# Test-time weight update, tree-routed leaf feed-forward layers, and softmax attention

A Trainium2 kernel in raw Bass, and a series of changes to it. Each change is traced through the code, then its result is given.

The kernel gathers embeddings, normalises them, accumulates gradients over 32 token tiles and applies one `adamw` step to its weights. The updated network and the node scores then give each token a leaf in each of three trees, and the pool queue scatters the token rows into `sorted_z` by leaf. A loop over 72 pairs of 128-row pages loads `z_d`, transposes it on the tensor engine, applies the leaf's two layers with weights that the vector engine copies into `w_d`, and stores `o_d` into `sorted_o`. Gathers bring the results back as queries, keys and values for a pipelined attention loop. Each engine runs its own queue, and counting semaphores such as `zst_ps`, `hid_ps`, `o_ready` and `o_stored` order writers and readers of the rotating slots.

## The inputs

The reference program's inputs, by name, type and shape:

~~~text
x: int32 [32, 128]
L0_tok_embeddings: float32 [50257, 256]
L0_attn_Wk: float32 [256, 256]
L0_attn_bk: float32 [256]
L0_attn_Wq: float32 [256, 256]
L0_attn_bq: float32 [256]
L0_attn_Wv: float32 [256, 256]
L0_attn_bv: float32 [256]
L0_attn_Wlr: float32 [256, 1]
L0_attn_blr: float32 [1]
L0_attn_W1: float32 [256, 256]
L0_attn_b1: float32 [256]
L0_attn_W2: float32 [256, 256]
L0_attn_b2: float32 [256]
L0_ffn_q_node_w: float32 [15, 256]
L0_ffn_q_node_b: float32 [15]
L0_ffn_q_w1: float32 [16, 256, 64]
L0_ffn_q_b1: float32 [16, 64]
L0_ffn_q_w2: float32 [16, 64, 256]
L0_ffn_q_b2: float32 [16, 256]
L0_ffn_k_node_w: float32 [15, 256]
L0_ffn_k_node_b: float32 [15]
L0_ffn_k_w1: float32 [16, 256, 64]
L0_ffn_k_b1: float32 [16, 64]
L0_ffn_k_w2: float32 [16, 64, 256]
L0_ffn_k_b2: float32 [16, 256]
L0_ffn_v_node_w: float32 [15, 256]
L0_ffn_v_node_b: float32 [15]
L0_ffn_v_w1: float32 [16, 256, 64]
L0_ffn_v_b1: float32 [16, 64]
L0_ffn_v_w2: float32 [16, 64, 256]
L0_ffn_v_b2: float32 [16, 256]
~~~

## The kernel

This version passes the check below. Parts that the changes do not touch are left out, as marked.

~~~python
from contextlib import ExitStack
import numpy as np
import concourse.bass as bass
from concourse import mybir
F32 = mybir.dt.float32
BF16 = mybir.dt.bfloat16
I32 = mybir.dt.int32
ALU = mybir.AluOpType
ACT = mybir.ActivationFunctionType
AX = mybir.AxisListType
P = 128
NSEQ, SEQ, D = 32, 128, 256
NTOK = NSEQ * SEQ
NT = NTOK // P
DC = D // P
NTREE, NLEAF, NNODE, HID = 3, 16, 15, 64
NL = NTREE * NLEAF
NN = NTREE * NNODE
ST = 48
NS = NTREE * ST
U = 4
SEG = HID * 2 + 1
TSEG = NLEAF * SEG
PAIRS = NS // 2
TP = ST // 2
SD = 8
DS = SD // 2
WS = 3
TC = 4
CH = TC * P
NCH = NTOK // CH
EPS = 1e-5
LR, WD, ADAM_EPS, MAX_ALR = 0.01, 0.01, 1e-8, 0.1
ATT_SCALE = 1.0 / 16.0
R_C1, R_BK, R_BV, R_B2, R_NODE, R_END = 0, 256, 512, 769, 1025, 1025 + NN
C_B2, C_B1, C_BQ, C_BK = 0, 2, 4, 6
def pipelined(eng, n, body, lead=0, lag=3, unroll=U, first=0):
    first, turns = max(first, -(-lag // unroll)), (n - lead) // unroll
    for t in range(-lead, first * unroll):
        body(t, t % unroll, t // unroll, lambda a: 0 <= a < n)
    with eng.Fori(first, turns) as g:
        for k in range(unroll):
            body(g * unroll + k, k, g, lambda a: True)
    for t in range(turns * unroll, n + lag):
        body(t, t % unroll, t // unroll, lambda a: 0 <= a < n)
def wait_count(eng, sem, count):
    if isinstance(count, int):
        if count > 0:
            eng.wait_ge(sem, count)
    else:
        eng.wait_ge(sem, count)
def wait_apart(eng, sem, count, spare):
    wait_count(eng, sem, count)
    if not isinstance(count, int):
        eng.memset(spare, 0.0)
def tower(nc, x_t, emb, wk, wk_t, wq, wv, w1, w2, w2_t, rows, cols, node_w, ffn_w1, ffn_w2a, ffn_w2b, ffn_b2, ffn_b2v, out):
    with ExitStack() as ctx:
        def sb(name, shape, dt=F32):
            return ctx.enter_context(nc.sbuf_tensor(name, shape, dt))
        def sem(name):
            return ctx.enter_context(nc.semaphore(name))
        sorted_z = [nc.dram_tensor(f"sorted_z{r}", (ST * P, D), F32).ap() for r in range(NTREE)]
        sorted_o = [nc.dram_tensor(f"sorted_o{r}", (ST * P, D), F32).ap() for r in range(NTREE)]
# ... lines 64 to 88 left out
        nbias = sb("nbias", [P, U])
        sloti = sb("sloti", [P, NT, NTREE], I32)
        page_i = sb("page_i", [NL, 2], I32)
        leafmap = sb("leafmap", [1, NS], I32)
        tab = sb("tab", [P, 3 * NL * SEG])
        tab3 = tab[:, :].rearrange("p (s m) -> p s m", s=3)
        esc = tab[:, 0:NL * SEG]
        zeros = tab[:, 0:NL * HID]
        weights = sb("weights", [P, 16 * D])
        w_ak = weights[:, 0:4 * D].rearrange("p (c n) -> p c n", c=DC)
        w_v = sb("w_v", [P, DC, D + 1])
        w_q = weights[:, 6 * D:8 * D].rearrange("p (c n) -> p c n", c=DC)
        w_1 = weights[:, 8 * D:10 * D].rearrange("p (c n) -> p c n", c=DC)
        w_2 = weights[:, 10 * D:12 * D].rearrange("p (c n) -> p c n", c=DC)
        w_2t = weights[:, 12 * D:14 * D].rearrange("p (c n) -> p c n", c=DC)
        w_kt = weights[:, 14 * D:16 * D].rearrange("p (c n) -> p c n", c=DC)
        bk3 = sb("bk3", [P, DC, 3])
        scr = tab[:, NL * SEG:3 * NL * SEG]
        w2a_tab, w2b_tab = scr[:, 0:NL * SEG], scr[:, NL * SEG:2 * NL * SEG]
        b2_01 = big[:, 0, :]
        b2_2 = scr.rearrange("p (s m) -> p s m", s=2)[:, :, 0:TSEG]
        at = [0]
        def cut(n, slots, src=scr):
            a = at[0]
            at[0] += n * slots
            return src[:, a:a + n * slots].rearrange("p (s n) -> p s n", s=slots)
        z_a, zt_a = cut(D, 4), cut(D, 2)
        h1_a, d_a, u1_a, s1_a, h1t_a = cut(D, 4), cut(D, 2), cut(D, 2), cut(D, 2), cut(D, 2)
        d1_a, s2_a, u2_a = cut(D, 4), cut(D, 2), cut(D, 2)
        w2tmp, d2_a, dh1_a, w1tmp = cut(D, 1), cut(D, 1), cut(D, 1), cut(D, 1)
        dp_a, da2_a, da2t_a, da1_a = cut(D, 4), cut(D, 4), cut(D, 2), cut(D, 2)
        acc_a = cut(2 * D, 1)[:, 0, :]
        assert at[0] <= 48 * D
        g1_sb = z_a[:, 0:2, :]
        gb1_row = d_a[0:1, 0, :]
        den_u = h1_a[:, 0:2, :]
        rec_u = z_a[:, 2:4, :]
        gb_sb = u1_a[:, 0, 0:4]
        gbd = u1_a[:, 0, 4:8]
        gbr = u1_a[:, 0, 8:12]
        at[0] = TSEG
        uq_b, h1q_b, ret_b = cut(CH, 2), cut(CH, 2), cut(CH, 2)
        z2_b = cut(D, TC)
        assert at[0] <= NL * SEG
        at[0] = NL * SEG + TSEG
        z2t_b = cut(D, TC)
        branch = cut(TC * NN, 1)[:, 0, :].bitcast(BF16).rearrange("p (g n e) -> p g n e", n=NNODE, e=2)
        l2 = cut(TC * NTREE * 2, 1)[:, 0, :].bitcast(BF16).rearrange("p (g n) -> p g n", n=4)
        l3 = cut(TC * NTREE * 4, 1)[:, 0, :].bitcast(BF16).rearrange("p (g n) -> p g n", n=8)
        ohsum = cut(NL // 2, 1)[:, 0, :].bitcast(BF16)
        before = cut(NL // 2, 1)[:, 0, :].bitcast(BF16)
        onehot_all = cut(NT * NL // 2, 1)[:, 0, :].bitcast(BF16).rearrange("p (t n) -> p t n", n=NL)
        rank_b = cut(TC * NL, 1)[:, 0, :].rearrange("p (t n) -> p t n", n=NL)
        place = cut(TC * NL, 1)[:, 0, :].rearrange("p (t n) -> p t n", n=NL)
        rows_b = cut(3 * NL, 1)[:, 0, :]
        slotf = cut(TC * NTREE, 1)[:, 0, :].rearrange("p (t r) -> p t r", r=NTREE)
        same48, tri48 = (cut(P, 1)[0:NL, 0, :] for _ in range(2))
        eye128 = cut(NL, 1)[0:NL, 0, :]
        leaf_no, leaf_row = (cut(NTREE, 1)[0:NL, 0, :] for _ in range(2))
        jdx, ended, owner = (cut(ST, 1)[0:NL, 0, :] for _ in range(3))
        diag = cut(3 * NL, 1)[0:NL, 0, :].rearrange("p (i n) -> p i n", n=NL)
        pg = cut(9, 1)[0:NL, 0, :]
        pg_off, pg_had, pg_move, pg_has, pg_new, pg_start, pg_offn, pg_end, pg_any = (pg[:, i:i + 1] for i in range(9))
        assert at[0] <= 2 * NL * SEG
        at[0] = 0
        z_d, o_d = cut(D, SD, weights), cut(D, SD, weights)
        zt_d = row_area[:, 0:4 * D].rearrange("p (s n) -> p s n", s=2)
        ht_d = w_v[:, :, :].rearrange("p c n -> p (c n)")[:, 0:4 * P].rearrange("p (s n) -> p s n", s=4)
        w_d = sb("w_d", [P, 2 * WS, 3 * SEG])
        at[0] = 0
        qk_e, qkt_e = cut(2 * D, U, esc), cut(2 * D, 2, esc)
        v_all, o_e = scr[:, 0:NT * D].rearrange("p (t d) -> p t d", d=D), cut(D, U, esc)
        p_e, pt_e = cut(P, U, esc), cut(P, 2, esc)
        mx_e, nm_e, sum_e, rec_e = cut(1, 4, esc), cut(1, 4, esc), cut(1, 4, esc), cut(1, 4, esc)
        ps = ctx.enter_context(nc.psum_tensor("ps", [P, 8, 512], F32))
# ... lines 164 to 199 left out
        score_ps, branch_ready, l2_ready, l3_ready = sem("score_ps"), sem("branch_ready"), sem("l2_ready"), sem("l3_ready")
        oh_ready, rank_ps, rank_kept = sem("oh_ready"), sem("rank_ps"), sem("rank_kept")
        ohsum_ready, before_ready = sem("ohsum_ready"), sem("before_ready")
        pageconst, pageconst_ready, pages_zero = sem("pageconst"), sem("pageconst_ready"), sem("pages_zero")
        cast_ready, shift_ready, has_ready, pages_ready = sem("cast_ready"), sem("shift_ready"), sem("has_ready"), sem("pages_ready")
        start_ps, offn_ready, move_ready, diag_ready = sem("start_ps"), sem("offn_ready"), sem("move_ready"), sem("diag_ready")
        end_ready, any_ready, ended_ready, owner_ready = sem("end_ready"), sem("any_ready"), sem("ended_ready"), sem("owner_ready")
        off_ready, had_ready, rows_ps, rows_kept = sem("off_ready"), sem("had_ready"), sem("rows_ps"), sem("rows_kept")
        inew_ready = sem("inew_ready")
        place_ready, slotf_ready, slot_ready = sem("place_ready"), sem("slotf_ready"), sem("slot_ready")
        nbias_ready, owner_ps, map_ready = sem("nbias_ready"), sem("owner_ps"), sem("map_ready")
        z_scattered = [sem(f"z_scattered{r}") for r in range(NTREE)]
        w1tab_ready = sem("w1tab_ready")
        w2tab_ready = [sem(f"w2tab_ready{r}") for r in range(NTREE)]
        zs_ready = [sem(f"zs_ready{k}") for k in range(U)]
        wd_ready = sem("wd_ready")
        zst_ps, zst_ready, hid_ps, hid_ready = sem("zst_ps"), sem("zst_ready"), sem("hid_ps"), sem("hid_ready")
        o_ps, o_ready = sem("o_ps"), sem("o_ready")
        o_stored = [sem(f"o_stored{k}") for k in range(U)]
        q_gathered, k_gathered = sem("q_gathered"), sem("k_gathered")
        v_gathered = [sem(f"v_gathered{k}") for k in range(U)]
        qk_ready = [sem(f"qk_ready{k}") for k in range(U)]
        qkt_ps, qkt_ready, att_ps = sem("qkt_ps"), sem("qkt_ready"), sem("att_ps")
        mx_ready, nm_ready, p_ready, pt_ps = sem("mx_ready"), sem("nm_ready"), sem("p_ready"), sem("pt_ps")
        pt_ready, pv_ps, rec_ready, out_ready = sem("pt_ready"), sem("pv_ps"), sem("rec_ready"), sem("out_ready")
        out_stored = [sem(f"out_stored{k}") for k in range(U)]
        FIRST_LOADS, WLOADS = 4, 6
        ZFILL = NS * P * D // (P * NL * HID)
        out_v = out.rearrange("s t d -> t s d")
        def chunked(w):
            return w.rearrange("(c p) n -> p c n", p=P)
        def leaves_of(i):
            return nc.values_load_multi_w_load_instructions(
                leafmap[0:1, 2 * i:2 * i + 4], engines=(mybir.EngineType.DVE,), min_val=0, max_val=NLEAF - 1)[1]
        def stats_upto(t):
            return max(t - U + 2, 1) if isinstance(t, int) else t - U + 2
        LAG = 3
        block = ctx.enter_context(nc.Block())
        @block.sync
        def _(sp):
            sp.dma_start(xidx[:, :], x_t).then_inc(x_ready, 16)
            for dst, src in ((w_kt, chunked(wk_t)), (w_1, chunked(w1)), (colsb[:, :], cols), (rowsf[:, :], rows)):
                sp.dma_start(dst, src).then_inc(first_ready, 16)
            for dst, src in ((w_ak[:, :, D:2 * D], chunked(wk)),
                             (w_v[:, :, :], chunked(wv)), (w_q, chunked(wq)), (w_2, chunked(w2)), (w_2t, chunked(w2_t)),
                             (nodew[:, :, :], chunked(node_w))):
                sp.dma_start(dst, src).then_inc(w_ready, 16)
            for k in range(U):
                sp.wait_ge(emb_ready[k], 16 * NT // U)
            sp.wait_ge(zf_ready, 1)
            for r in range(NTREE):
                fill = sorted_z[r].rearrange("(a p b) d -> a p (b d)", p=P, b=NL * HID // D)
                for a in range(ZFILL // NTREE):
                    sp.dma_start(fill[a], zeros).then_inc(z_filled, 16)
            sp.wait_ge(z_filled, 16 * ZFILL)
            sp.dma_start(esc, ffn_w1).then_inc(w1tab_ready, 16)
            sp.wait_ge(upd_ready, 2)
            def load_w2(r):
                a, b = r * TSEG, (r + 1) * TSEG
                sp.dma_start(w2a_tab[:, a:b], ffn_w2a[:, a:b]).then_inc(w2tab_ready[r], 16)
                sp.dma_start(w2b_tab[:, a:b], ffn_w2b[:, a:b]).then_inc(w2tab_ready[r], 16)
            load_w2(0)
            sp.wait_ge(a1q_ps, DC * NCH)
            sp.wait_ge(h1q_ready, DC * NCH)
            sp.dma_start(b2_01, ffn_b2.to_broadcast([P, 2 * NLEAF * D])).then_inc(b2_ready, 16)
            def load_qk(t, k):
                sp.dma_start(qk_e[:, k, :].rearrange("p (s o d) -> p s o d", s=2, o=1),
                             qk_all[:, :, bass.ds(t, 1), :]).then_inc(qk_ready[k], 16)
            def first_qk():
                sp.wait_ge(q_gathered, 16 * NT)
                sp.wait_ge(k_gathered, 16 * NT)
                sp.wait_ge(wd_ready, NS)
                for t in range(U):
                    load_qk(t, t)
            def load(i):
                r, n, j = i // TP, i % TP, i % DS
                if i >= DS:
                    sp.wait_ge(zst_ps, i - DS + 1)
                sp.dma_start(z_d[:, 2 * j:2 * j + 2, :],
                             sorted_z[r][n * 2 * P:(n + 1) * 2 * P, :].rearrange("(s p) d -> p s d", p=P)
                             ).then_inc(zs_ready[j], 16)
            sp.wait_ge(map_ready, 1)
            sp.wait_ge(slot_ready, NCH)
            sp.wait_ge(z2_kept, NCH)
            for i in range(PAIRS):
                if i % TP == 0:
                    sp.wait_ge(z_scattered[i // TP], 16 * NT)
                load(i)
                if i == DS:
                    load_w2(1)
                if i == 2 * DS:
                    load_w2(2)
                if i == TP + DS:
                    sp.wait_ge(wd_ready, ST)
                    sp.dma_start(b2_2, ffn_b2v.to_broadcast([P, 2 * TSEG]).rearrange("p (s m) -> p s m", s=2)
                                 ).then_inc(b2v_ready, 16)
            first_qk()
            def e_body(t, k, g, ok):
                if ok(t) and not (isinstance(t, int) and t < U):
                    wait_count(sp, qkt_ps, t - U + 1)
                    load_qk(t, k)
                s = t - E_LAG
                if ok(s):
                    sk = (k - E_LAG) % U
                    wait_count(sp, out_ready, s + 1)
                    sp.dma_start(out_v[:, bass.ds(s, 1), :], o_e[:, sk:sk + 1, :]).then_inc(out_stored[sk], 16)
            E_LAG = 8
            pipelined(sp, NT, e_body, lag=E_LAG)
            for k in range(U):
                sp.wait_ge(out_stored[k], 16 * (NT // U))
        @block.gpsimd
        def _(pool):
            pool.wait_ge(x_ready, 16)
            def gather_embedding(t):
                k = t % U
                if t >= U:
                    pool.wait_ge(emb_ready[k], 16 * (t // U))
                pool.indirect_dma_start(out=h_all[:, t, :], out_offset=None, in_=emb,
                                        in_offset=bass.IndirectOffsetOnAxis(ap=xidx[:, t:t + 1], axis=0)
                                        ).then_inc(emb_ready[k], 16)
            for t in range(U):
                gather_embedding(t)
            pool.memset(ident[:, :], 0.0).then_inc(id_zero, 1)
            pool.memset(ones[:, :], 1.0).then_inc(id_zero, 1)
            pool.memset(onesb[:, :], 1.0).then_inc(id_zero, 1)
            pool.memset(split[:, :], -1.0).then_inc(id_zero, 1)
            pool.wait_ge(id_zero, 4)
            pool.affine_select(out=ident[:, :], in_=ident[:, :], compare_op=ALU.not_equal, fill=1.0, base=0,
                               pattern=[[-1, P]], channel_multiplier=1).then_inc(const_ready, 1)
            pool.affine_select(out=tri[:, :], in_=onesb[:, :], compare_op=ALU.is_gt, fill=0.0, base=0,
                               pattern=[[1, P]], channel_multiplier=-1).then_inc(const_ready, 1)
            pool.memset(mhalf[:, :], -0.5).then_inc(const_ready, 1)
            pool.affine_select(out=split[:, :], in_=split[:, :], compare_op=ALU.is_ge, fill=0.0, base=-1,
# ... lines 333 to 369 left out
            def const(ins):
                counted[0] += 1
                ins.then_inc(pageconst, 1)
                pool.wait_ge(pageconst, counted[0])
# ... lines 374 to 390 left out
            def places(b):
                def row(i):
                    return rows_b[:, i * NL:(i + 1) * NL].unsqueeze(1).to_broadcast([P, TC, NL])
                pool.wait_ge(inew_ready, b + 1)
                steps = ((row(2), ALU.mult), (row(0), ALU.add), (rank_b, ALU.add),
                         (onehot_all[:, b * TC:(b + 1) * TC, :], ALU.mult))
                for i, (y, op) in enumerate(steps):
                    pool.tensor_tensor(place, place, y, op).then_inc(place_ready, 1)
                    pool.wait_ge(place_ready, len(steps) * b + i + 1)
            def scatter(r, b):
                for t in range(b * TC, (b + 1) * TC):
                    pool.indirect_dma_start(out=sorted_z[r], out_offset=bass.IndirectOffsetOnAxis(ap=sloti[:, t, r:r + 1], axis=0),
                                            in_=z2_all[:, t, :], in_offset=None).then_inc(z_scattered[r], 16)
            pool.wait_ge(z_filled, 16 * ZFILL)
            for c in range(1, NCH + 4):
# ... lines 406 to 417 left out
            for r in range(NTREE):
                for k in range(U):
                    pool.wait_ge(o_stored[k], 16 * (r + 1) * ST // SD)
                if r == 0:
                    for i in range(NTREE):
                        pool.wait_ge(z_scattered[i], 16 * NT)
                if r == 2:
                    pool.wait_ge(wd_ready, NS)
                for t in range(NT):
# ... lines 427 to 430 left out
                    done = (q_gathered, k_gathered, v_gathered[k])[r]
                    pool.indirect_dma_start(out=dst, out_offset=None, in_=sorted_o[r],
                                            in_offset=bass.IndirectOffsetOnAxis(ap=sloti[:, t, r:r + 1], axis=0)
                                            ).then_inc(done, 16)
        @block.scalar
        def _(act):
# ... lines 437 to 478 left out
                        wait_count(act, a1q_ps, (c + 1) * DC + j + 1)
                        wait_count(act, h1q_ready, (c + 1) * DC)
                        act.activation(uq_b[:, j, :], ps[:, j, :], ACT.Silu,
                                       bias=newcols[:, C_B1 + j:C_B1 + j + 1]).then_inc(uq_ready, 1)
                if ok(c - 2):
                    wait_count(act, z2t_ps, c - 1)
                    wait_count(act, score_ps, c - 2)
                    for j in range(2):
                        act.copy(z2t_b[:, 2 * j:2 * j + 2, :], ps[:, 2 + j, :].rearrange("p (t n) -> p t n", t=2)
                                 ).then_inc(z2t_ready, 1)
                if ok(c - 3):
                    wait_count(act, rank_ps, c - 2)
                    wait_count(act, place_ready, 4 * (c - 3))
                    act.copy(rank_b, ps_rank).then_inc(rank_kept, 1)
                if ok(c):
                    for j in range(DC):
                        wait_count(act, a2q_ps, c * DC + j + 1)
                        wait_count(act, ret_ps, c)
                        act.activation(ret_b[:, j, :], ps[:, 2 + j, :], ACT.Silu,
                                       bias=newcols[:, C_B2 + j:C_B2 + j + 1]).then_inc(uq2_ready, 1)
                if ok(c - 1):
                    wait_count(act, nbias_ready, c)
                    wait_count(act, z2t_ps, c - 1)
                    wait_count(act, z2_kept, c - 1)
                    for j in range(TC):
                        act.activation(z2_b[:, j, :], h_all[:, bass.ds((c - 1) * TC + j, 1), :].rearrange("p o d -> p (o d)"),
                                       ACT.Identity, bias=nbias[:, j:j + 1], scale=rstd[:, j:j + 1]).then_inc(z2_ready, 1)
                if ok(c - 3):
                    wait_count(act, rows_ps, c - 2)
                    act.copy(rows_b, ps_rows).then_inc(rows_kept, 1)
                if ok(c - 1):
                    wait_count(act, z2_ready, TC * c)
                    act.copy(z2_all[:, bass.ds((c - 1) * TC, TC), :], z2_b[:, :, :]).then_inc(z2_kept, 1)
            act.wait_ge(upd_ready, 1)
            pipelined(act, NCH, b_body, lead=1, lag=3, unroll=1, first=4)
            act.wait_ge(map_ready, 1)
            def store(i):
                r, n, j = i // TP, i % TP, i % DS
                act.wait_ge(o_ready, 2 * (i + 1))
                act.dma_start(sorted_o[r][n * 2 * P:(n + 1) * 2 * P, :].rearrange("(s p) d -> p s d", p=P),
                              o_d[:, 2 * j:2 * j + 2, :]).then_inc(o_stored[j], 16)
            for t in range(PAIRS + LAG):
                if t < PAIRS:
                    act.wait_ge(zst_ps, t + 1)
                    if t >= 2:
                        act.wait_ge(hid_ps, t - 1)
                    act.copy(zt_d[:, t % 2, :], ps[:, t % 2, :]).then_inc(zst_ready, 1)
                s = t - 1
                if 0 <= s < PAIRS:
                    act.wait_ge(hid_ps, s + 1)
                    if s >= 4:
                        act.wait_ge(o_ps, s - 3)
                    for h in range(2):
                        half = slice(h * HID, (h + 1) * HID)
                        act.activation(ht_d[half, s % 4, :], ps[half, 2 + s % 2, 0:P], ACT.Relu,
                                       bias=w_d[half, 2 * (s % WS) + h, 2 * HID:2 * HID + 1]).then_inc(hid_ready, 1)
                if t >= LAG:
                    store(t - LAG)
            act.wait_ge(wd_ready, NS)
            act.activation(exp_dry[:, :], newcols[:, 0:1], ACT.Exp)
            def e_body(t, k, g, ok):
                if ok(t):
                    wait_count(act, qkt_ps, t + 1)
                    wait_count(act, att_ps, t - 1)
                    act.copy(qkt_e[:, k % 2, :], ps[:, k % 2, :]).then_inc(qkt_ready, 1)
                s = t - 1
                if ok(s):
                    wait_count(act, nm_ready, s + 1)
                    wait_count(act, pt_ps, s - U + 1)
                    wait_count(act, rec_ready, s - U + 1)
                    sk = (k - 1) % U
                    act.activation(p_e[:, sk, :], ps[:, 2 + sk % 2, 0:P], ACT.Exp, bias=nm_e[:, sk, :],
                                   scale=ATT_SCALE, accum_out=sum_e[:, sk, :]).then_inc(p_ready, 1)
            pipelined(act, NT, e_body, first=2)
        @block.vector
        def _(dve):
            chain = {}
            def link(which, ins):
                chain[which.name] = chain.get(which.name, 0) + 1
                ins.then_inc(which, 1)
                dve.wait_ge(which, chain[which.name])
            def tile_of_h(t):
                return h_all[:, bass.ds(t, 1), :].rearrange("p o d -> p (o d)")
            for j in range(U):
                dve.wait_ge(emb_ready[j], 16)
                dve.bn_stats(stat6[:, j, :], h_all[:, j, :]).then_inc(stat_done, 1)
            dve.wait_ge(stat_done, U)
            for j in range(U):
                dve.bn_aggr(mv[:, j, :], stat6[:, j, :]).then_inc(aggr_done, 1)
            dve.wait_ge(aggr_done, U)
            dve.tensor_scalar(vare[:, :], mv[:, :, 1], EPS, None, ALU.add).then_inc(var_done, 1)
            def split_rows(a, b):
                row, part, rem = rowsf[:, a:b], scr[0:3, 8 * D + a:8 * D + b].bitcast(BF16)[:, 0:b - a], scr[0:3, 16 * D + a:16 * D + b]
                link(chained, dve.tensor_copy(part, row))
                link(chained, dve.scalar_tensor_tensor(out=rem, in0=part, scalar=split[:, 0:1], in1=row, op0=ALU.mult, op1=ALU.add))
                link(chained, dve.tensor_copy(part, rem))
                link(chained, dve.scalar_tensor_tensor(out=rem, in0=part, scalar=split[:, 1:2], in1=rem, op0=ALU.mult, op1=ALU.add))
                dve.tensor_copy(rowsb[:, a:b], rem).then_inc(rowsb_ready, 1)
# ... lines 577 to 583 left out
            def a_body(t, k, g, ok):
                k2, km1, km2 = k % 2, (k - 1) % U, (k - 2) % U
                s = t + 1
                if ok(s):
                    sk = (k + 1) % U
                    wait_count(dve, rstd_done, stats_upto(s))
                    wait_count(dve, grad_ps, s - U + 1)
                    dve.tensor_scalar(z_a[:, sk, :], tile_of_h(s), mv[:, sk, 0:1], rstd[:, sk:sk + 1],
                                      ALU.subtract, ALU.mult).then_inc(z_ready, 1)
                    if ok(s + U):
# ... lines 594 to 628 left out
                if ok(t):
# ... lines 630 to 632 left out
                    wait_count(dve, u1_ready, t + 1)
                    dve.tensor_tensor(h1_a[:, k, :], ps_ak[:, D:2 * D], u1_a[:, k2, :], ALU.add).then_inc(h1_ready, 1)
                    wait_count(dve, h1_ready, t + 1)
                    wait_count(dve, alr_ready, t + 1)
                    dve.tensor_tensor(d_a[:, k2, :], h1_a[:, k, :], ps_v, ALU.subtract).then_inc(dv_ready, 1)
            pipelined(dve, NT, a_body, lead=1 + U, first=2)
            dve.wait_ge(grad_ps, NT)
            dve.wait_ge(sum1_done, NT)
            dve.wait_ge(sum2_done, NT)
            def adamw(g, den, rec, w, new):
                link(chained, dve.tensor_scalar(rec, g, -1.0, None, ALU.mult))
                link(chained, dve.tensor_tensor(den, g, rec, ALU.max))
                link(chained, dve.tensor_scalar(den, den, ADAM_EPS, -1.0 / LR, ALU.add, ALU.mult))
                link(chained, dve.reciprocal(rec, den))
                link(chained, dve.tensor_tensor(den, g, rec, ALU.mult))
                link(chained, dve.scalar_tensor_tensor(out=new, in0=w, scalar=1.0 - LR * WD, in1=den,
                                                        op0=ALU.mult, op1=ALU.add))
# ... lines 650 to 653 left out
            dve.wait_ge(gw1_ps, 1)
            adamw(ps[:, 0, :].rearrange(half, c=DC), den_u, rec_u, w_1, w_1)
            dve.memset(stat6[:, 0, 0:1], 0.0).then_inc(upd_ready, 1)
            adamw(ps_g2.rearrange(half, c=DC), den_u, rec_u, w_2, w_2)
            dve.memset(stat6[:, 0, 1:2], 0.0).then_inc(upd_ready, 1)
            dve.wait_ge(upd_ready, 2)
# ... lines 660 to 664 left out
            def pages(b):
                wait_count(dve, rank_ps, b + 1)
                dve.tensor_scalar(page_i[:, 0:1], ps_cnt, float(P - 1), None, ALU.add).then_inc(cast_ready, 1)
                dve.tensor_tensor(before, before, ohsum, ALU.add).then_inc(before_ready, 1)
                wait_count(dve, cast_ready, b + 1)
                dve.tensor_scalar(page_i[:, 1:2], page_i[:, 0:1], 7, None, ALU.logical_shift_right).then_inc(shift_ready, 1)
                wait_count(dve, shift_ready, b + 1)
                wait_count(dve, had_ready, b)
                dve.tensor_copy(pg_has, page_i[:, 1:2]).then_inc(has_ready, 1)
                wait_count(dve, has_ready, b + 1)
                dve.tensor_tensor(pg_new, pg_has, pg_had, ALU.subtract).then_inc(pages_ready, 1)
# ... lines 676 to 698 left out
            def in_new_page(b):
                wait_count(dve, rank_kept, b + 1)
                wait_count(dve, rows_kept, b + 1)
                wait_count(dve, slotf_ready, b)
                dve.tensor_tensor(place, rank_b, rows_b[:, NL:2 * NL].unsqueeze(1).to_broadcast([P, TC, NL]), ALU.is_ge
                                  ).then_inc(inew_ready, 1)
            def slots(b):
                wait_count(dve, place_ready, 4 * (b + 1))
                wait_apart(dve, slot_ready, b, spare[:, 14:15])
                dve.tensor_reduce(slotf, place.rearrange("p t (r l) -> p t r l", r=NTREE), AX.X, ALU.add).then_inc(slotf_ready, 1)
                wait_count(dve, slotf_ready, b + 1)
                dve.tensor_copy(sloti[:, bass.ds(b * TC, TC), :], slotf).then_inc(slot_ready, 1)
            def ret_add(c, j):
                wait_count(dve, uq2_ready, DC * c + j + 1)
                dve.tensor_tensor(ret_b[:, j, :], ret_b[:, j, :], h1q_b[:, j, :], ALU.add).then_inc(ret_ready, 1)
# ... lines 714 to 754 left out
                    wait_count(dve, rstd2_done, c)
                    dve.scalar_tensor_tensor(out=nbias[:, :], in0=mv[:, :, 0], scalar=-1.0, in1=rstd[:, :],
                                             op0=ALU.mult, op1=ALU.mult).then_inc(nbias_ready, 1)
                if ok(c):
                    ret_add(c, 1)
                if ok(c - 2):
                    b = c - 2
                    wait_count(dve, score_ps, b + 1)
                    sc = ps[:, 6, 0:TC * NL].rearrange("p (t n) -> p t n", n=NL)[:, :, 0:NN]
                    br = branch[:, :, :, :].rearrange("p (t r) n e -> p t (r n) e", r=NTREE)
                    dve.tensor_scalar(br[:, :, :, 0], sc, 0.0, None, ALU.is_lt).then_inc(branch_ready, 1)
                    dve.tensor_scalar(br[:, :, :, 1], sc, 0.0, None, ALU.is_ge).then_inc(branch_ready, 1)
                    wait_count(dve, branch_ready, 2 * (b + 1))
                    def level(dst, src, n):
                        dve_out = dst.rearrange("p g (i e) -> p g i e", e=2)
                        a = src.unsqueeze(3).to_broadcast([P, TC * NTREE, n, 2])
                        return dve.tensor_tensor(dve_out, a, branch[:, :, n - 1:2 * n - 1, :], ALU.mult)
                    level(l2[:, :, :], branch[:, :, 0, :], 2).then_inc(l2_ready, 1)
                    wait_count(dve, l2_ready, b + 1)
                    level(l3[:, :, :], l2[:, :, :], 4).then_inc(l3_ready, 1)
                    wait_count(dve, l3_ready, b + 1)
                    oh = onehot_all[:, bass.ds(b * TC, TC), :]
                    level(oh.rearrange("p t (r l) -> p (t r) l", r=NTREE), l3[:, :, :], 8).then_inc(oh_ready, 1)
                    wait_apart(dve, oh_ready, b + 1, spare[:, 8:9])
                    wait_apart(dve, before_ready, b, spare[:, 9:10])
                    with nc.allow_low_precision(reason="counts up to 32 are exact in bfloat16"):
                        dve.tensor_reduce(ohsum, oh.rearrange("p t n -> p n t"), AX.X, ALU.add
                                          ).then_inc(ohsum_ready, 1)
                if drain and c > NCH and ok(c - 3):
                    in_new_page(c - 3)
                    if c == NCH + 2:
                        slots(c - 3)
            pipelined(dve, NCH, b_body, lag=4, unroll=1, first=5)
            dve.wait_ge(owner_ps, 1)
            dve.tensor_copy(leafmap[:, :], ps[0:1, 7, 0:NS]).then_inc(map_ready, 1)
            dve.wait_ge(w1tab_ready, 16)
            dve.wait_ge(map_ready, 1)
            leaf = {}
            for t in range(-1, PAIRS + 2):
                s = t - 2
                if s >= 0:
                    r, j = s // TP, s % DS
                    if s == 0:
                        dve.wait_ge(b2_ready, 16)
                    if s == 2 * TP:
                        dve.wait_ge(b2v_ready, 16)
                    dve.wait_ge(o_ps, s + 1)
                    if s >= DS:
                        dve.wait_ge(o_stored[j], 16 * (s // DS))
                    for h in range(2):
                        n = leaf[2 * s + h]
                        if r < 2:
                            dve.tensor_tensor(o_d[:, 2 * j + h, :], ps[:, 4 + 2 * h + s % 2, 0:D],
                                              b2_01[:, bass.ds(r * NLEAF * D + n * D, D)], ALU.add).then_inc(o_ready, 1)
                        else:
                            dve.tensor_tensor(o_d[:, 2 * j + h, :].rearrange("p (e n) -> p e n", e=2),
                                              ps[:, 4 + 2 * h + s % 2, 0:D].rearrange("p (e n) -> p e n", e=2),
                                              b2_2[:, :, bass.ds(n * SEG, P)], ALU.add).then_inc(o_ready, 1)
                s = t + 1
                if s < PAIRS:
                    if s % 2 == 0:
                        leaf.update(zip(range(2 * s, 2 * s + 4), leaves_of(s)))
                    if s % TP == 0:
                        dve.wait_ge(w2tab_ready[s // TP], 32)
                    if s >= WS:
                        dve.wait_ge(o_ps, s - WS + 1)
                    for h in range(2):
                        dve.tensor_copy(w_d[:, 2 * (s % WS) + h, :].rearrange("p (s m) -> p s m", s=3),
                                        tab3[:, :, bass.ds(s // TP * TSEG + leaf[2 * s + h] * SEG, SEG)]).then_inc(wd_ready, 1)
            def e_body(t, k, g, ok):
                s = t - 1
                if ok(s):
                    sk = (k - 1) % U
                    wait_count(dve, att_ps, s + 1)
                    dve.tensor_reduce(mx_e[:, sk, :], ps[:, 2 + sk % 2, 0:P], AX.X, ALU.max).then_inc(mx_ready, 1)
                    wait_count(dve, mx_ready, s + 1)
                    wait_count(dve, p_ready, s - U + 1)
                    dve.tensor_scalar(nm_e[:, sk, :], mx_e[:, sk, :], -ATT_SCALE, None, ALU.mult).then_inc(nm_ready, 1)
                s = t - 3
                if ok(s):
                    sk = (k - 3) % U
                    wait_count(dve, pt_ps, s + 1)
                    wait_count(dve, pv_ps, s - 1)
                    dve.tensor_copy(pt_e[:, sk % 2, :], ps[:, 4 + sk % 2, 0:P]).then_inc(pt_ready, 1)
                s = t - 4
                if ok(s):
                    sk = (k - 4) % U
                    wait_count(dve, p_ready, s + 1)
                    dve.reciprocal(rec_e[:, sk, :], sum_e[:, sk, :]).then_inc(rec_ready, 1)
                    wait_count(dve, rec_ready, s + 1)
                    wait_count(dve, pv_ps, s + 1)
                    wait_count(dve, out_stored[sk], (g + (k - 4) // U) * 16)
                    dve.scalar_tensor_tensor(out=o_e[:, sk:sk + 1, :], in0=ps[:, 6 + sk % 2:7 + sk % 2, 0:D],
                                             scalar=rec_e[:, sk, :], in1=h_all[:, bass.ds(s, 1), :],
                                             op0=ALU.mult, op1=ALU.add).then_inc(out_ready, 1)
            pipelined(dve, NT, e_body, lag=4, first=2)
        @block.tensor
        def _(pe):
            def product(dst, lhs, rhs, last=None, start=True, skip=False):
                for c in range(DC):
                    m = pe.matmul(dst, lhs(c), rhs(c), start=start and c == 0, stop=c == DC - 1 if last is None else last,
                                  skip_group_check=skip)
                return m
            def turn(dst, src, n=DC, step=P):
                for c in range(n):
                    m = pe.transpose(dst[:, c * P:(c + 1) * P], src[:, c * step:(c + 1) * step], ident[:, :])
                return m
# ... lines 862 to 873 left out
            def add_row(dst, col, n):
                return pe.matmul(dst, onesb[0:3, :], rowsb[:, col:col + n], start=False, stop=True)
            def a_body(t, k, g, ok):
# ... lines 877 to 883 left out
                if ok(s):
                    sk = (k - 3) % U
                    wait_count(pe, da1_ready, s + 1)
                    for dst, lhs, rhs in ((ps_g2, h1_a[:, sk, :], da2_a[:, sk, :]), (ps_g1, z_a[:, sk, :], da1_a[:, sk % 2, :])):
                        for c in range(DC):
                            m = pe.matmul(dst[:, c * D:(c + 1) * D], lhs[:, c * P:(c + 1) * P], rhs,
# ... lines 890 to 892 left out
                if ok(s):
                    wait_count(pe, h1_ready, s + 1)
                    wait_count(pe, da2t_ready, s)
                    turn(ps_turn, h1_a[:, (k - 1) % U, :]).then_inc(h1t_ps, 1)
                s = t - 2
                if ok(s):
# ... lines 899 to 910 left out
                if ok(s):
                    wait_count(pe, z_ready, s + 1)
                    turn(ps_turn, z_a[:, (k + 1) % U, :]).then_inc(zt_ps, 1)
                if ok(t):
                    zt = zt_a[:, k % 2, :]
# ... lines 916 to 1015 left out
            m.then_inc(owner_ps, 1)
            pe.wait_ge(map_ready, 1)
            for t in range(PAIRS + 2):
                if t < PAIRS:
                    pe.wait_ge(zs_ready[t % DS], 16 * (t // DS + 1))
                    if t >= 2:
                        pe.wait_ge(zst_ready, t - 1)
                    turn(ps[:, t % 2, :], z_d[:, 2 * (t % DS):2 * (t % DS) + 2, :].rearrange("p s d -> p (s d)"), n=4
                         ).then_inc(zst_ps, 1)
                s = t - 2
                if s >= 0:
                    pe.wait_ge(hid_ready, 2 * (s + 1))
                    if s >= 2:
                        pe.wait_ge(o_ready, 2 * (s - 1))
                    for h in range(2):
                        half = slice(h * HID, (h + 1) * HID)
# ... lines 1032 to 1034 left out
                s = t - 1
                if 0 <= s < PAIRS:
                    pe.wait_ge(zst_ready, s + 1)
                    pe.wait_ge(wd_ready, 2 * (s + 1))
# ... lines 1039 to 1046 left out
                    m.then_inc(hid_ps, 1)
            pe.wait_ge(o_ready, NS)
            def e_body(t, k, g, ok):
                if ok(t):
                    wait_count(pe, qk_ready[k], (g + 1) * 16)
                    wait_count(pe, qkt_ready, t - 1)
                    turn(ps[:, k % 2, :], qk_e[:, k, :], n=2 * DC).then_inc(qkt_ps, 1)
                s = t - 3
                if ok(s):
                    j = (k - 3) % 2
                    wait_count(pe, p_ready, s + 1)
                    wait_count(pe, pt_ready, s - 1)
                    pe.transpose(ps[:, 4 + j, 0:P], p_e[:, (k - 3) % U, :], ident[:, :]).then_inc(pt_ps, 1)
                s = t - 1
                if ok(s):
                    j = (k - 1) % 2
                    wait_count(pe, qkt_ready, s + 1)
                    wait_count(pe, p_ready, s - 1)
                    product(ps[:, 2 + j, 0:P], lambda c: qkt_e[:, j, D + c * P:D + (c + 1) * P],
                            lambda c: qkt_e[:, j, c * P:(c + 1) * P]).then_inc(att_ps, 1)
                s = t - 4
                if ok(s):
                    sk = (k - 4) % U
                    wait_count(pe, v_gathered[sk], (g + (k - 4) // U + 1) * 16)
                    wait_count(pe, pt_ready, s + 1)
                    wait_count(pe, out_ready, s - 1)
                    pe.matmul(ps[:, 6 + sk % 2, 0:D], pt_e[:, sk % 2, :],
                              v_all[:, bass.ds(s, 1), :].rearrange("p o d -> p (o d)"), start=True, stop=True).then_inc(pv_ps, 1)
            pipelined(pe, NT, e_body, lag=4, first=2)
def kernel(**inputs):
# ... lines 1077 to 1107 left out
    args = [nc.dram_tensor(n, v.shape, mybir.dt.from_np(v.dtype), kind="ExternalInput").ap() for n, v in arrays.items()]
    args.append(nc.dram_tensor("out", (NSEQ, SEQ, D), F32, kind="ExternalOutput").ap())
# ... lines 1110 to 1113 left out
~~~

## The check

Each version is built for the chip and then run in the instruction-level simulator with its race detector on. The run must end, and the outputs must be finite and agree with the reference within bounds. A version can fail by a data race (a PSUM bank conflict among them), a semaphore race, a deadlock, NaN or inf, wrong values, a read of memory that it has not written, or a refusal by the build. The simulator fills memory that was never written with NaN and refuses most reads of bytes that still belong to an earlier tile.

## Change 1, to the kernel above

~~~diff
--- before.py
+++ after.py
@@ -271,6 +271,7 @@
                 sp.wait_ge(wd_ready, NS)
                 for t in range(U):
                     load_qk(t, t)
+            LAG = 5
             def load(i):
                 r, n, j = i // TP, i % TP, i % DS
                 if i >= DS:
@@ -278,13 +279,19 @@
                 sp.dma_start(z_d[:, 2 * j:2 * j + 2, :],
                              sorted_z[r][n * 2 * P:(n + 1) * 2 * P, :].rearrange("(s p) d -> p s d", p=P)
                              ).then_inc(zs_ready[j], 16)
+            def store(i):
+                r, n, j = i // TP, i % TP, i % DS
+                sp.wait_ge(o_ready, 2 * (i + 1))
+                sp.dma_start(sorted_o[r][n * 2 * P:(n + 1) * 2 * P, :].rearrange("(s p) d -> p s d", p=P),
+                             o_d[:, 2 * j:2 * j + 2, :]).then_inc(o_stored[j], 16)
             sp.wait_ge(map_ready, 1)
             sp.wait_ge(slot_ready, NCH)
             sp.wait_ge(z2_kept, NCH)
-            for i in range(PAIRS):
-                if i % TP == 0:
-                    sp.wait_ge(z_scattered[i // TP], 16 * NT)
-                load(i)
+            for i in range(PAIRS + LAG):
+                if i < PAIRS:
+                    if i % TP == 0:
+                        sp.wait_ge(z_scattered[i // TP], 16 * NT)
+                    load(i)
                 if i == DS:
                     load_w2(1)
                 if i == 2 * DS:
@@ -293,7 +300,10 @@
                     sp.wait_ge(wd_ready, ST)
                     sp.dma_start(b2_2, ffn_b2v.to_broadcast([P, 2 * TSEG]).rearrange("p (s m) -> p s m", s=2)
                                  ).then_inc(b2v_ready, 16)
-            first_qk()
+                if i >= LAG:
+                    if i - LAG == PAIRS - 2:
+                        first_qk()
+                    store(i - LAG)
             def e_body(t, k, g, ok):
                 if ok(t) and not (isinstance(t, int) and t < U):
                     wait_count(sp, qkt_ps, t - U + 1)
@@ -512,19 +522,14 @@
             act.wait_ge(upd_ready, 1)
             pipelined(act, NCH, b_body, lead=1, lag=3, unroll=1, first=4)
             act.wait_ge(map_ready, 1)
-            def store(i):
-                r, n, j = i // TP, i % TP, i % DS
-                act.wait_ge(o_ready, 2 * (i + 1))
-                act.dma_start(sorted_o[r][n * 2 * P:(n + 1) * 2 * P, :].rearrange("(s p) d -> p s d", p=P),
-                              o_d[:, 2 * j:2 * j + 2, :]).then_inc(o_stored[j], 16)
-            for t in range(PAIRS + LAG):
+            for t in range(PAIRS + 1):
                 if t < PAIRS:
                     act.wait_ge(zst_ps, t + 1)
                     if t >= 2:
                         act.wait_ge(hid_ps, t - 1)
                     act.copy(zt_d[:, t % 2, :], ps[:, t % 2, :]).then_inc(zst_ready, 1)
                 s = t - 1
-                if 0 <= s < PAIRS:
+                if s >= 0:
                     act.wait_ge(hid_ps, s + 1)
                     if s >= 4:
                         act.wait_ge(o_ps, s - 3)
@@ -532,8 +537,6 @@
                         half = slice(h * HID, (h + 1) * HID)
                         act.activation(ht_d[half, s % 4, :], ps[half, 2 + s % 2, 0:P], ACT.Relu,
                                        bias=w_d[half, 2 * (s % WS) + h, 2 * HID:2 * HID + 1]).then_inc(hid_ready, 1)
-                if t >= LAG:
-                    store(t - LAG)
             act.wait_ge(wd_ready, NS)
             act.activation(exp_dry[:, :], newcols[:, 0:1], ACT.Exp)
             def e_body(t, k, g, ok):
~~~

The change moves the `store` of `o_d` into `sorted_o` from the scalar queue to the sync queue, five pairs behind `load`, with `first_qk` ahead of the last two stores. Two things are to be checked: whether every `o_stored` wait before an `o_d` slot is rewritten can be met in the sync queue's order, and whether `first_qk`'s waits can be met with two stores still unissued.

Before writing pair `s`, from pair 4 on, the vector engine executes `dve.wait_ge(o_stored[j], 16 * (s // DS))`, which asks for the store of pair `s - 4`. The sync queue issues that store in pass `s + 1`, behind `load(s + 1)`. That load needs `zst_ps` at `s - 2`, the transpose of pair `s - 3`; the last output ahead of it, pair `s - 6`, needs `o_ready` only through pair `s - 8`. The store itself needs pair `s - 4` written, which uses loads up to `s - 2`, already issued. The wait for `wd_ready` at `ST` in pass 28 needs the copy for pair 23, which follows the output of pair 20 and so store 16, issued in pass 21. Every wait points backwards, so each slot is freed.

`first_qk` runs in pass 75, with stores 0 to 69 issued. `q_gathered` and `k_gathered` come from the gathers with `r` 0 and 1, which need 96 and 192 on each `o_stored[k]`: pairs 0 to 23 and 0 to 47. The gathers that need 288 come later on the pool queue. `wd_ready` at 144 needs the copy for pair 71, which follows the output of pair 68 and so store 64. Stores 70 and 71 then follow; their pairs' writes need only stores 66 and 67.

Verdict: it passes the check.

Result: the version passed the check.

## Change 2, to the kernel above

~~~diff
--- before.py
+++ after.py
@@ -524,7 +524,7 @@
                         act.wait_ge(hid_ps, t - 1)
                     act.copy(zt_d[:, t % 2, :], ps[:, t % 2, :]).then_inc(zst_ready, 1)
                 s = t - 1
-                if 0 <= s < PAIRS:
+                if s >= 0:
                     act.wait_ge(hid_ps, s + 1)
                     if s >= 4:
                         act.wait_ge(o_ps, s - 3)
~~~

The change replaces the test `0 <= s < PAIRS` in the scalar engine's loop over `range(PAIRS + LAG)` with `s >= 0`. Two things are to be checked: whether `hid_ps` reaches `s + 1` for every `s` that enters the branch, and whether the increments of `hid_ready` and the writes to `ht_d` match the pairs the tensor engine consumes.

The tensor engine counts `m.then_inc(hid_ps, 1)` inside its own `if 0 <= s < PAIRS`, once for each of pairs 0 to 71, so `hid_ps` ends at 72. The scalar loop runs `t` from 0 to 74, so `s` reaches 73. At `t` 73 the branch is entered with `s` 72, and `act.wait_ge(hid_ps, s + 1)` asks for 73. That count is never reached.

By then `hid_ready` is 144, which meets the tensor engine's last `2 * (s + 1)`. Writes to `ht_d` for pairs 72 and 73 would have no consumer, but the wait stands in front of them.

In the same pass `store(t - LAG)` would be `store(70)`. Stores 70 and 71 are therefore not issued, and `o_stored[2]` holds 17 stores, 272, where the pool queue needs 288 before the gathers with `r` 2. The scalar engine also stays short of its attention loop. The tensor engine waits there for `qkt_ready` at 1 after two `qkt_ps` increments, the vector engine for `att_ps` at 1, and sync for `qkt_ps` at 3. Every queue stands still.

Verdict: it deadlocks.

Result: the version deadlocked.

~~~text
DeadlockException: Deadlock detected!
simulate(): machine quiescent with 24 timeline(s) still parked — deadlock:
  core 0 I-10650: parked on DeviceAcquire { device: Engine { engine: PE, component: WAIT_STAGE }, role: OTHER, parts: DeviceParts { mask: 65535, mode: 0 } }
  core 0 I-10650: parked on SemWait { wait: SyncWait { sync_type: semaphore, id: 241, ant_name: Some("qkt_ready"), wait_mode: sem_ge_imm, wait_value: Some(1), wait_reg: None }, receive_overhead_ns: 29 }
  core 0 I-10651: parked on DeviceAcquire { device: Engine { engine: PE, component: WAIT_STAGE }, role: OTHER, parts: DeviceParts { mask: 65535, mode: 0 } }
  core 0 I-10653: parked on DeviceAcquire { device: Engine { engine: PE, component: WAIT_STAGE }, role: OTHER, parts: DeviceParts { mask: 65535, mode: 0 } }
[cut]
~~~

## Change 3, on top of change 1

~~~diff
--- before.py
+++ after.py
@@ -233,7 +233,6 @@
                 leafmap[0:1, 2 * i:2 * i + 4], engines=(mybir.EngineType.DVE,), min_val=0, max_val=NLEAF - 1)[1]
         def stats_upto(t):
             return max(t - U + 2, 1) if isinstance(t, int) else t - U + 2
-        LAG = 3
         block = ctx.enter_context(nc.Block())
         @block.sync
         def _(sp):
@@ -791,7 +790,6 @@
             dve.wait_ge(owner_ps, 1)
             dve.tensor_copy(leafmap[:, :], ps[0:1, 7, 0:NS]).then_inc(map_ready, 1)
             dve.wait_ge(w1tab_ready, 16)
-            dve.wait_ge(map_ready, 1)
             leaf = {}
             for t in range(-1, PAIRS + 2):
                 s = t - 2
~~~

The change removes the outer `LAG = 3` and the vector engine's `dve.wait_ge(map_ready, 1)` ahead of the loop that calls `leaves_of`. Two things are to be checked: whether every remaining use of `LAG` finds a definition in its scope, and whether the `tensor_copy` into `leafmap` is complete before `leaves_of` loads values from it.

The sync function assigns its own `LAG = 5`, and `range(PAIRS + LAG)`, `if i >= LAG` and `store(i - LAG)` all stand in that function. The scalar loop runs over `range(PAIRS + 1)`. These uses do not need the outer assignment, so removing it changes nothing.

`dve.tensor_copy(leafmap[:, :], ps[0:1, 7, 0:NS])` writes the map and raises `map_ready`. Between it and the loop the vector queue now has only `dve.wait_ge(w1tab_ready, 16)`, which counts the sync DMA of `ffn_w1` into `esc` and says nothing of the copy. The loop starts at `t` = -1, where `s` is 0, and `leaves_of(0)` loads `leafmap[0:1, 0:4]` into registers on the vector queue.

The Trainium skill's PSUM page states that the sequencer waits for earlier instructions to be dispatched to the engine, not to complete. Standing later on the same queue therefore does not put the load behind the copy's write. The `map_ready` waits on sync, scalar and tensor hold only those queues. The load reaches `leafmap` while it is still unwritten; on a chip it could pick up whatever those bytes held before.

Verdict: it reads memory that it has not written, or goes out of bounds.

Result: the version read memory that it had not written, or went out of bounds.

~~~text
RuntimeError: Attempt to read data for sbuf tensor leafmap (id: 30) accessed memory that's uninitialized
~~~
